# A change to a kernel

A Trainium2 kernel in raw Bass for eight cores. Each change is traced through the code before it is run; then its result is given, and at the end why.

## The inputs

From the reference program:

~~~python
kernel_name = 'mk_xattn_ffn_d1_seqx_r2_7c7620'
~~~

The reference program's inputs, by name, type and shape, before any split over the cores:

~~~text
x: float32 [4, 2048, 512]
ctx_1024: float32 [4, 77, 512]
fside_Bx16xSxS2_0: float32 [4, 16, 2048, 77]
L0_xattn_wq_w: float32 [512, 512]
L0_xattn_wk_w: float32 [512, 512]
L0_xattn_wv_w: float32 [512, 512]
L0_xattn_proj_w: float32 [512, 512]
L0_xattn_proj_b: float32 [512]
L0_ffn_w_fc: float32 [2048, 512]
L0_ffn_b_fc: float32 [2048]
L0_ffn_w_proj: float32 [512, 2048]
L0_ffn_b_proj: float32 [512]
~~~

## The kernel

This version passes the check below. Parts that the changes do not touch are left out, as marked.

~~~python
from contextlib import ExitStack
import numpy as np
import concourse.bass as bass
from concourse import mybir
ALU = mybir.AluOpType
ACT = mybir.ActivationFunctionType
AX_X = mybir.AxisListType.X
F32 = mybir.dt.float32
F32R = mybir.dt.float32r
BF16 = mybir.dt.bfloat16
I32 = mybir.dt.int32
CORES = 8
P = 128
HEADS = 16
EPS = 1e-5
BLOCK = 32
M_BITS = 3
EXPONENT = 0x7F800000
TINY = 2.0 ** -126
MAGIC = 1.5 * 2.0 ** (23 - M_BITS)
def at_least(eng, sem, value):
    if value > 0:
        eng.wait_ge(sem, value)
def xattn_ffn(nc, x, ctx_t, bias, wq, wk, wv, wp, proj_b, w_fc, b_fc, w_proj, b_proj, out, b_scratch):
    S, D = x.shape
    KEYS = ctx_t.shape[1]
    F = w_fc.shape[0]
    DC, FC = D // P, F // P
    HD = D // HEADS
    HG = P // HD
    G = HEADS // HG
    GK = HG * KEYS
    SC = HEADS * KEYS
    HH = HEADS // 2
    NPT = -(-GK // P)
    PR = -(-GK // NPT)
    STARTS = [min(c * PR, GK - PR) for c in range(NPT)]
    VD = HD + 1
    GV = HG * VD
    TILES = S // P
    QT = 4
    NB, XB = F // BLOCK, D // BLOCK
    B_FC, B_PROJ, B_OUT, BS = 0, F // D, F // D + 1, F // D + 2
    BR = BS * D // P
    WCH = F // D
    WCHUNKS = 2 * (F // (WCH * P))
    assert TILES == 2 * QT and G == 4 and WCH == 4 and HG * HD == P and WCHUNKS == 8
    stack = ExitStack()
    with stack:
        def sb(name, shape, dt):
            return stack.enter_context(nc.sbuf_tensor(name, shape, dt))
        def sem(name):
            return stack.enter_context(nc.semaphore(name))
        def by_block(ap, n):
            return ap.rearrange("p (n k) -> p n k", n=n)
        def spread(ap, n, k):
            return ap.unsqueeze(2).to_broadcast([P, n, k])
        ident = sb("ident", [P, P], F32)
        ident_bf = sb("ident_bf", [P, P], BF16)
        wq_hi = sb("wq_hi", [P, DC, D], F32R)
        wq_lo = sb("wq_lo", [P, DC, D], F32R)
        wp_hi = sb("wp_hi", [P, DC, D], F32R)
        wp_lo = sb("wp_lo", [P, DC, D], F32R)
        wfc_t = sb("wfc_t", [P, DC, F], BF16)
        wpj_t = sb("wpj_t", [P, FC, D], BF16)
        keys_hi = sb("keys_hi", [P, G, GK], F32R)
        keys_lo = sb("keys_lo", [P, G, GK], F32R)
        pairs = sb("pairs", [P, G * NPT * (GV + P)], F32)
        vals = pairs[:, 0:G * NPT * GV].rearrange("p (g c n) -> p g c n", g=G, c=NPT)
        prob_t = pairs[:, G * NPT * GV:].rearrange("p (g n) -> p g n", g=G)
        x_all = sb("x_all", [P, TILES, D], F32)
        pick = sb("pick", [P, BS, P], BF16)
        b_rows = sb("b_rows", [P, D], BF16)
        ctx_sb = sb("ctx_sb", [P, DC, KEYS], F32)
        v_rows = sb("v_rows", [P, HEADS, VD], F32)
        bias_in = sb("bias_in", [P, 2, SC], F32)
        xn = sb("xn", [P, QT, D], F32)
        xn_hi = sb("xn_hi", [P, DC, QT * P], F32R)
        xn_lo = sb("xn_lo", [P, DC, QT * P], F32R)
        q_hi = sb("q_hi", [P, 2, G, QT * P], F32R)
        q_lo_first = sb("q_lo_first", [P, G, QT, P], F32R)
        prob = sb("prob", [P, 2, SC], F32)
        o_rows = sb("o_rows", [P, D], F32)
        o_hi = sb("o_hi", [P, G, P], F32R)
        o_lo = sb("o_lo", [P, G, P], F32R)
# ... lines 86 to 121 left out
        psum = stack.enter_context(nc.psum_tensor("psum", [P, 8 * 512], F32))
        banks = psum[:].rearrange("p (b n) -> p b n", b=8)
        bank = [banks[:, b, :] for b in range(8)]
        TP_BANKS, AV_BANK, TO_BANK, PJ_BANK = (5, 4), 6, 4, 5
        K_BANK, V_BANK = 4, 6
        T1_BANKS = (0, 1, 2, 3, 4, 5, 6, 7)
        T3_BANKS, D_BANKS, T4_BANK = (0, 1, 0, 5) + (0,) * (TILES - 4), (4, 5), 6
        av = banks[:, AV_BANK:AV_BANK + 2, 0:2 * GV].rearrange("p b (h v) -> p b h v", v=VD)
        ident_zero, ident_ready, zeroed = sem("ident_zero"), sem("ident_ready"), sem("zeroed")
        x_loaded = [sem(f"x_loaded{t}") for t in range(TILES)]
        wq_loaded = [sem(f"wq_loaded{i}") for i in range(2)]
        wk_loaded, wv_loaded, wp_loaded = sem("wk_loaded"), sem("wv_loaded"), sem("wp_loaded")
        ctx_loaded, b_loaded = sem("ctx_loaded"), sem("b_loaded")
        b_hi_ready, b_rest_ready, b_mid_ready = sem("b_hi_ready"), sem("b_rest_ready"), sem("b_mid_ready")
        pick_steps = sem("pick_steps")
        b_lo_ready, b_stored, b_rows_ready = sem("b_lo_ready"), sem("b_stored"), sem("b_rows_ready")
        bias_loaded = [sem(f"bias_loaded{i}") for i in range(2)]
        vals_placed = sem("vals_placed")
        wq_hi_ready, wq_lo_ready = sem("wq_hi_ready"), sem("wq_lo_ready")
        wp_hi_ready, wp_lo_ready = sem("wp_hi_ready"), sem("wp_lo_ready")
        k_done, keys_hi_ready, keys_lo_ready = sem("k_done"), sem("keys_hi_ready"), sem("keys_lo_ready")
        v_done, v_rows_ready = sem("v_done"), sem("v_rows_ready")
        ln1_stats, ln1_moments, ln1_ve, ln1_rstd = sem("ln1_stats"), sem("ln1_moments"), sem("ln1_ve"), sem("ln1_rstd")
        xn_ready, t1_done, xn_hi_ready, xn_lo_ready = sem("xn_ready"), sem("t1_done"), sem("xn_hi_ready"), sem("xn_lo_ready")
        q_done, q_hi_ready, q_lo_ready = sem("q_done"), sem("q_hi_ready"), sem("q_lo_ready")
        s_done, biased, max_ready, exp_ready = sem("s_done"), sem("biased"), sem("max_ready"), sem("exp_ready")
        t2_done, prob_t_ready, av_done = sem("t2_done"), sem("prob_t_ready"), sem("av_done")
# ... lines 149 to 153 left out
        wchunk_sum, wchunk_q, wchunk_t, wchunk_out = sem("wchunk_sum"), sem("wchunk_q"), sem("wchunk_t"), sem("wchunk_out")
# ... lines 155 to 157 left out
        x_sum, xq_ready, t3_done, xq_t_ready = sem("x_sum"), sem("xq_ready"), sem("t3_done"), sem("xq_t_ready")
        u_done, gelu_ready, h_sum_pool = sem("u_done"), sem("gelu_ready"), sem("h_sum_pool")
        h_amax, h_exp, h_mag, h_sum = sem("h_amax"), sem("h_exp"), sem("h_mag"), sem("h_sum")
        hq_ready, t4_done, hq_t_ready = sem("hq_ready"), sem("t4_done"), sem("hq_t_ready")
        d_done, y_ready, y_stored = sem("d_done"), sem("y_ready"), sem("y_stored")
        Q_AT = {1: (0, 1), 2: (2, 3)}
        W_AT = {t: (t,) for t in range(TILES)}
        WQ_AT = {1: (2,), 2: (3, 4), 3: (5,), 4: (6,), 5: (7,)}
        NORM_AT = {4: (0,), 5: (1,)}
        PREP_AT = {6: (0, 1), 7: (2,)}
        WARM_UP = 48
        DVE_PARTS = [(0, 1)] * (TILES - 1) + [(0, 1, 2, 3)]
        POOL_PARTS = [(2, 3)] * (TILES - 1) + [()]
        def parts_before(parts, t, k):
            return sum(len(p) for p in parts[:t]) + parts[t].index(k)
        def chunks_before(step):
            return sum(len(c) for s, c in W_AT.items() if s < step)
        runs = []
        for c in range(NPT):
            i = STARTS[c] if c == 0 else STARTS[c - 1] + PR
            while i < STARTS[c] + PR:
                h, k = divmod(i, KEYS)
# ... lines 180 to 184 left out
        def _(sp):
            def load_x(t):
                sp.dma_start(x_all[:, t, :], x[t * P:(t + 1) * P, :]).then_inc(x_loaded[t], 16)
            def load_weight(dst, src, loaded):
                sp.dma_start(dst, src.rearrange("(r p) d -> p r d", p=P)).then_inc(loaded, 16)
            def load_b(src, first, n):
                rows = slice(first * (D // P), (first + n) * (D // P))
                sp.dma_start(b_raw[rows], src.rearrange("(r n) -> r n", n=P)).then_inc(b_loaded, 16)
            def place_b():
                sp.wait_ge(b_lo_ready, 1)
                sp.dma_start(b_scratch.rearrange("t (r n) -> r t n", n=P), b_terms).then_inc(b_stored, 16)
                sp.wait_ge(b_stored, 16)
                sp.wait_ge(zeroed, 8)
                sp.dma_start(b_rows[0:3 * BS, :], b_scratch.rearrange("t (s n) -> (t s) n", n=D)).then_inc(b_rows_ready, 16)
            def load_bias(t):
                at_least(sp, biased, 2 * (t - 1))
                sp.dma_start(bias_in[:, t % 2, :], bias[t * P:(t + 1) * P, :]).then_inc(bias_loaded[t % 2], 16)
            def load_chunk(c):
                at_least(sp, wchunk_q, c - 1)
                if c < WCHUNKS // 2:
                    src = w_fc[c * WCH * P:(c + 1) * WCH * P, :].rearrange("(r p) d -> p r d", p=P)
                    dst = hid[:, c % 2, :].rearrange("p (r d) -> p r d", r=WCH)
                else:
                    r = c - WCHUNKS // 2
                    src, dst = w_proj[r * P:(r + 1) * P, :], hid[:, c % 2, :]
                sp.dma_start(dst, src).then_inc(wchunk_loaded[c % 2], 16)
            def place_values():
                sp.wait_ge(v_rows_ready, 1)
                sp.wait_ge(zeroed, 7)
                for c, r, k, n, h in runs:
                    src = v_rows[k:k + n].rearrange("k (g h) v -> k g h v", h=HG)[:, :, h, :]
                    sp.dma_start(vals[r:r + n, :, c, h * VD:(h + 1) * VD], src).then_inc(vals_placed, 16)
            for t in range(QT):
                load_x(t)
            load_weight(ctx_sb[:], ctx_t, ctx_loaded)
            load_b(b_fc, B_FC, F // D)
            load_b(proj_b, B_PROJ, 1)
            load_b(b_proj, B_OUT, 1)
            load_weight(wk_raw, wk, wk_loaded)
            for i in range(2):
                part = slice(i * (D // 2), (i + 1) * (D // 2))
                load_weight(wq_raw[:, :, part], wq[:, part], wq_loaded[i])
            for t in range(QT, TILES):
# ... lines 228 to 239 left out
            for t in range(TILES):
                sp.wait_ge(y_ready, t + 1)
                sp.dma_start(out[t * P:(t + 1) * P, :], x_all[:, t, :]).then_inc(y_stored, 16)
            sp.wait_ge(y_stored, 16 * TILES)
        @block.gpsimd
        def _(pool):
            nc.gpsimd.memset(eps[:], EPS).then_inc(zeroed, 1)
            nc.gpsimd.memset(neg_half[:], -0.5).then_inc(zeroed, 1)
            nc.gpsimd.memset(neg_one[:], -1.0).then_inc(zeroed, 1)
            nc.gpsimd.memset(ident[:], 0.0).then_inc(ident_zero, 1)
            nc.gpsimd.memset(ident_bf[:], 0.0).then_inc(ident_zero, 1)
            pool.wait_ge(ident_zero, 2)
            for m in (ident, ident_bf):
                nc.gpsimd.affine_select(out=m[:], in_=m[:], compare_op=ALU.not_equal, fill=1.0, base=0,
                                        pattern=[[-1, P]], channel_multiplier=1).then_inc(ident_ready, 1)
            def rstd1(pair):
                tiles = slice(pair * 2, (pair + 1) * 2)
                pool.wait_ge(ln1_moments, (pair + 1) * 2)
                nc.gpsimd.tensor_tensor(ve1[:, tiles], mv1[:, tiles, 1], eps[:], ALU.add).then_inc(ln1_ve, 1)
                pool.wait_ge(ln1_ve, pair + 1)
                nc.gpsimd.tensor_tensor(rs1[:, tiles], ve1[:, tiles], neg_half[:], ALU.pow).then_inc(ln1_rstd, 1)
            def quantize_weights(c):
                w, magic = by_block(hid[:, c % 2, :], NB), spread(hmag[:, c % 2, :], NB, BLOCK)
                pool.wait_ge(wchunk_mag, c + 1)
                nc.gpsimd.tensor_tensor(w, w, magic, ALU.add).then_inc(wchunk_sum, 1)
                at_least(pool, wchunk_t, 2 * (c - 1))
                pool.wait_ge(wchunk_sum, c + 1)
                nc.gpsimd.tensor_tensor(by_block(hq[:, c % 2, :], NB), w, magic, ALU.subtract).then_inc(wchunk_q, 1)
            def place_pick():
                nc.gpsimd.memset(pick[:], 0.0).then_inc(pick_steps, 1)
                for term in range(3):
                    pool.wait_ge(pick_steps, term + 1)
                    nc.gpsimd.affine_select(out=pick[:], in_=pick[:], compare_op=ALU.not_equal, fill=1.0,
                                            base=-BS * term, pattern=[[-1, BS], [0, P]],
                                            channel_multiplier=1).then_inc(pick_steps, 1)
            def split_b():
                pool.wait_ge(b_loaded, 3 * 16)
                nc.gpsimd.tensor_copy(b_terms[:, 0, :], b_raw).then_inc(b_hi_ready, 1)
                pool.wait_ge(b_hi_ready, 1)
                nc.gpsimd.tensor_tensor(b_rest, b_raw, b_terms[:, 0, :], ALU.subtract).then_inc(b_rest_ready, 1)
                pool.wait_ge(b_rest_ready, 1)
                nc.gpsimd.tensor_copy(b_terms[:, 1, :], b_rest).then_inc(b_mid_ready, 1)
                pool.wait_ge(b_mid_ready, 1)
                nc.gpsimd.tensor_tensor(b_terms[:, 2, :], b_rest, b_terms[:, 1, :], ALU.subtract).then_inc(b_lo_ready, 1)
            def rstd2(t):
                col = slice(t, t + 1)
                pool.wait_ge(ln2_moments, t + 1)
                nc.gpsimd.tensor_tensor(ve2[:, col], mv2[:, t, 1:2], eps[:, 0:1], ALU.add).then_inc(ln2_ve, 1)
                nc.gpsimd.tensor_tensor(nm2[:, col], mv2[:, t, 0:1], neg_one[:], ALU.mult)
                pool.wait_ge(ln2_ve, t + 1)
                nc.gpsimd.tensor_tensor(rs2[:, col], ve2[:, col], neg_half[:, 0:1], ALU.pow).then_inc(ln2_rstd, 1)
                pool.wait_ge(ln2_rstd, t + 1)
                nc.gpsimd.tensor_tensor(nmr2[:, col], nm2[:, col], rs2[:, col], ALU.mult).then_inc(ln2_scales, 1)
            def quantize_x(t):
                pool.wait_ge(x_sum, t + 1)
                at_least(pool, t3_done, t - 1)
                nc.gpsimd.tensor_tensor(by_block(xq[:, t % 2, :], XB), by_block(xn2[:, t % 2, :], XB),
                                        spread(xmag[:, t % 2, :], XB, BLOCK), ALU.subtract).then_inc(xq_ready, 1)
            rstd1(0)
            rstd1(1)
            nc.gpsimd.memset(keys_hi[:].bitcast(F32), 0.0).then_inc(zeroed, 1)
            nc.gpsimd.memset(keys_lo[:].bitcast(F32), 0.0).then_inc(zeroed, 1)
            nc.gpsimd.memset(v_rows[:], 1.0).then_inc(zeroed, 1)
            nc.gpsimd.memset(vals, 0.0).then_inc(zeroed, 1)
            nc.gpsimd.memset(b_rows[:], 0.0).then_inc(zeroed, 1)
            split_b()
            place_pick()
            rstd1(2)
            rstd1(3)
            quantize_weights(0)
            pool.wait_ge(wp_hi_ready, 1)
            nc.gpsimd.tensor_tensor(wp_lo[:], wp_raw, wp_hi[:].bitcast(F32), ALU.subtract).then_inc(wp_lo_ready, 1)
            quantize_weights(1)
            for t in range(TILES):
                for s in PREP_AT.get(t, ()):
                    quantize_x(s)
                for c in WQ_AT.get(t, ()):
                    quantize_weights(c)
                if t >= 2:
                    rstd2(t - 2)
            def hidden_sums(t):
                pool.wait_ge(h_mag, t + 1)
                for k in POOL_PARTS[t]:
                    rows = by_block(hid_slot[t % 3][:, k * D:(k + 1) * D], XB)
                    nc.gpsimd.tensor_tensor(rows, rows, spread(hmag[:, t % 2, k * XB:(k + 1) * XB], XB, BLOCK),
                                            ALU.add).then_inc(h_sum_pool, 1)
            def quantize_hidden(t):
                at_least(pool, t4_done, 2 * (t - 1))
                for k in range(4):
                    if k in DVE_PARTS[t]:
                        pool.wait_ge(h_sum, parts_before(DVE_PARTS, t, k) + 1)
                    else:
                        pool.wait_ge(h_sum_pool, parts_before(POOL_PARTS, t, k) + 1)
                    part = slice(k * D, (k + 1) * D)
                    nc.gpsimd.tensor_tensor(by_block(hq[:, t % 2, part], XB), by_block(hid_slot[t % 3][:, part], XB),
                                            spread(hmag[:, t % 2, k * XB:(k + 1) * XB], XB, BLOCK),
                                            ALU.subtract).then_inc(hq_ready, 1)
# ... lines 337 to 345 left out
        def _(act):
            def evacuate_xn(t):
                act.wait_ge(t1_done, t + 1)
                at_least(act, q_done, t // QT * G)
                cols = slice(t % QT * P, (t % QT + 1) * P)
                nc.scalar.copy(xn_hi[:, :, cols], bank[T1_BANKS[t]].rearrange("p (c n) -> p c n", c=DC)
                               ).then_inc(xn_hi_ready, 1)
            def evacuate_q(half, g, b):
                act.wait_ge(q_done, half * G + g + 1)
                nc.scalar.copy(q_hi[:, half, g, :], bank[b]).then_inc(q_hi_ready, 1)
            def exponentials(t, first, groups):
                for g in range(first, first + groups):
                    act.wait_ge(max_ready, 2 * t + g // 2 + 1)
                    for h in range(g * HG, (g + 1) * HG):
                        part = prob[:, t % 2, h * KEYS:(h + 1) * KEYS]
                        last = nc.scalar.activation(part, part, ACT.Exp, bias=nmx[:, t % 2, h:h + 1])
                    last.then_inc(exp_ready, 1)
            def evacuate_probs(t, g):
                if g == 0:
                    at_least(act, av_done, 2 * t)
                act.wait_ge(t2_done, G * t + g + 1)
                nc.scalar.copy(prob_t[0:PR, g, :], bank[TP_BANKS[g % 2]][0:PR, 0:NPT * P]).then_inc(prob_t_ready, 1)
            def evacuate_o(t):
                act.wait_ge(to_done, t + 1)
                at_least(act, pj_done, t)
                nc.scalar.copy(o_hi[:].rearrange("p a b -> p (a b)"), bank[TO_BANK]).then_inc(o_hi_ready, 1)
            def evacuate_weights(c):
                for hf in range(2):
                    act.wait_ge(wchunk_t, 2 * c + hf + 1)
                    src = bank[2 + hf].bitcast(BF16)
                    if c < WCHUNKS // 2:
                        act.wait_ge(v_done, 1)
                        dst = wfc_t[:].rearrange("p k (c r m) -> p c r k m", r=WCH, m=P)[:, c, 2 * hf:2 * hf + 2]
                        src = src.rearrange("p (r k m) -> p r k m", r=2, k=DC)
                    else:
                        act.wait_ge(wp_lo_ready, 1)
                        r = c - WCHUNKS // 2
                        dst = wpj_t[:, hf * (FC // 2):(hf + 1) * (FC // 2), r * P:(r + 1) * P]
                        src = src.rearrange("p (k m) -> p k m", m=P)
                    nc.scalar.copy(dst, src).then_inc(wchunk_out, 1)
            def normalize2(t):
                act.wait_ge(ln2_scales, t + 1)
                at_least(act, xq_ready, t - 1)
                nc.scalar.activation(xn2[:, t % 2, :], x_all[:, t, :], ACT.Identity, bias=nmr2[:, t:t + 1],
                                     scale=rs2[:, t:t + 1]).then_inc(xn2_ready, 1)
            def evacuate_xq(t):
                act.wait_ge(t3_done, t + 1)
                at_least(act, u_done, 4 * (t - 1))
                nc.scalar.copy(xq_t[:, t % 2].rearrange("p a b -> p (a b)"),
                               bank[T3_BANKS[t]].bitcast(BF16)[:, 0:D]).then_inc(xq_t_ready, 1)
            def gelu(t, k):
                part = hid_slot[t % 3][:, k * D:(k + 1) * D]
                act.wait_ge(u_done, 4 * t + k + 1)
                at_least(act, hq_ready, 4 * (t - 2))
                nc.scalar.activation(part, bank[k], ACT.Gelu).then_inc(gelu_ready, 1)
            def evacuate_hq(t, hf):
                act.wait_ge(t4_done, 2 * t + hf + 1)
                at_least(act, d_done, t - 1)
                nc.scalar.copy(hq_t[:, t % 2, hf * (FC // 2):(hf + 1) * (FC // 2), :].rearrange("p a b -> p (a b)"),
                               bank[T4_BANK + hf].bitcast(BF16)).then_inc(hq_t_ready, 1)
            def upper_wq(i):
                part = slice(i * (D // 2), (i + 1) * (D // 2))
                act.wait_ge(wq_loaded[i], 16)
                nc.scalar.copy(wq_hi[:, :, part], wq_raw[:, :, part]).then_inc(wq_hi_ready, 1)
# ... lines 410 to 414 left out
            for h in range(HG):
                rows = slice(h * HD, (h + 1) * HD)
                nc.scalar.mul(keys_hi[rows, :, h * KEYS:(h + 1) * KEYS],
                              bank[K_BANK][rows, 0:GK].rearrange("p (g k) -> p g k", g=G),
                              float(HD) ** -0.5).then_inc(keys_hi_ready, 1)
            upper_wq(1)
            evacuate_q(0, 0, 0)
# ... lines 422 to 490 left out
        def _(dve):
            def moments1(pair):
                tiles = (2 * pair, 2 * pair + 1)
                for t in tiles:
                    dve.wait_ge(x_loaded[t], 16)
                    nc.vector.bn_stats(st1[:, t, :], x_all[:, t, :]).then_inc(ln1_stats, 1)
                for t in tiles:
                    dve.wait_ge(ln1_stats, t + 1)
                    nc.vector.bn_aggr(mv1[:, t, :], st1[:, t, :]).then_inc(ln1_moments, 1)
            def normalize1(t):
                dve.wait_ge(ln1_rstd, t // 2 + 1)
                at_least(dve, t1_done, t - QT + 1)
                nc.vector.tensor_scalar(xn[:, t % QT, :], x_all[:, t, :], mv1[:, t, 0:1], rs1[:, t:t + 1],
                                        ALU.subtract, ALU.mult).then_inc(xn_ready, 1)
            def lower_xn(t):
                cols = slice(t % QT * P, (t % QT + 1) * P)
                dve.wait_ge(xn_hi_ready, t + 1)
                nc.vector.tensor_tensor(xn_lo[:, :, cols], bank[T1_BANKS[t]].rearrange("p (c n) -> p c n", c=DC),
                                        xn_hi[:, :, cols].bitcast(F32), ALU.subtract).then_inc(xn_lo_ready, 1)
            def lower_wq(i):
                part = slice(i * (D // 2), (i + 1) * (D // 2))
                dve.wait_ge(wq_hi_ready, i + 1)
                nc.vector.tensor_tensor(wq_lo[:, :, part], wq_raw[:, :, part], wq_hi[:, :, part].bitcast(F32),
                                        ALU.subtract).then_inc(wq_lo_ready, 1)
            def lower_q(half, g, b):
                dve.wait_ge(q_hi_ready, half * G + g + 1)
                nc.vector.tensor_tensor(q_lo[half][:, g], bank[b].rearrange("p (t n) -> p t n", n=P),
                                        q_hi[:, half, g, :].bitcast(F32).rearrange("p (t n) -> p t n", n=P),
                                        ALU.subtract).then_inc(q_lo_ready, 1)
            def bias_added(t, hf):
                cols = slice(hf * HH * KEYS, (hf + 1) * HH * KEYS)
                dve.wait_ge(bias_loaded[t % 2], 16 * (t // 2 + 1))
                dve.wait_ge(s_done, 2 * t + hf + 1)
                at_least(dve, t2_done, G * (t - 1))
                nc.vector.tensor_tensor(prob[:, t % 2, cols].rearrange("p (g n) -> p g n", g=2),
                                        banks[:, 2 * hf:2 * hf + 2, 0:GK],
                                        bias_in[:, t % 2, cols].rearrange("p (g n) -> p g n", g=2),
                                        ALU.add).then_inc(biased, 1)
            def maxima(t, hf):
                cols = slice(hf * HH * KEYS, (hf + 1) * HH * KEYS)
                dve.wait_ge(biased, 2 * t + hf + 1)
                nc.vector.tensor_reduce(nmx[:, t % 2, hf * HH:(hf + 1) * HH],
                                        prob[:, t % 2, cols].rearrange("p (h k) -> p h k", h=HH),
                                        AX_X, ALU.max, negate=True).then_inc(max_ready, 1)
            def normalize_o(t):
                dve.wait_ge(av_done, 2 * t + 2)
                sums = rz[:].rearrange("p (b h) -> p b h", b=2)
                nc.vector.reciprocal(sums, av[:, :, :, HD]).then_inc(rz_ready, 1)
                dve.wait_ge(rz_ready, t + 1)
                at_least(dve, to_done, t)
                if t == 0:
                    dve.wait_ge(b_stored, 16)
                nc.vector.tensor_tensor(o_rows[:].rearrange("p (b h d) -> p b h d", b=2, h=HH), av[:, :, :, 0:HD],
                                        sums.unsqueeze(3).to_broadcast([P, 2, HH, HD]), ALU.mult).then_inc(o_ready, 1)
            def lower_o(t):
                dve.wait_ge(o_hi_ready, t + 1)
                nc.vector.tensor_tensor(o_lo[:].rearrange("p a b -> p (a b)"), bank[TO_BANK],
                                        o_hi[:].rearrange("p a b -> p (a b)").bitcast(F32),
                                        ALU.subtract).then_inc(o_lo_ready, 1)
            def residual(t):
                dve.wait_ge(pj_done, t + 1)
                nc.vector.tensor_tensor(x_all[:, t, :], bank[PJ_BANK], x_all[:, t, :], ALU.add).then_inc(x2_ready, 1)
            def weight_maxima(c, hf):
                half = slice(hf * (F // 2), (hf + 1) * (F // 2))
                dve.wait_ge(wchunk_loaded[c % 2], 16 * (c // 2 + 1))
                nc.vector.tensor_reduce(ham[:, hf * (NB // 2):(hf + 1) * (NB // 2)], by_block(hid[:, c % 2, half], NB // 2),
                                        AX_X, ALU.max, apply_absolute_value=True).then_inc(wchunk_amax, 1)
            def scale_weights(c):
                dve.wait_ge(wchunk_amax, 2 * c + 2)
                nc.vector.tensor_scalar(hexp, ham[:].bitcast(I32), EXPONENT, None,
                                        ALU.bitwise_and).then_inc(wchunk_exp, 1)
                dve.wait_ge(wchunk_exp, c + 1)
                at_least(dve, wchunk_q, c - 1)
                nc.vector.tensor_scalar(hmag[:, c % 2, :], ham[:], TINY, MAGIC,
                                        ALU.max, ALU.mult).then_inc(wchunk_mag, 1)
            def stats2(t):
                dve.wait_ge(x2_ready, t + 1)
                nc.vector.bn_stats(st2[:, t, :], x_all[:, t, :]).then_inc(ln2_stats, 1)
            def moments2(t):
                dve.wait_ge(ln2_stats, t + 1)
                nc.vector.bn_aggr(mv2[:, t, :], st2[:, t, :]).then_inc(ln2_moments, 1)
            def maxima_x(t):
                dve.wait_ge(xn2_ready, t + 1)
                nc.vector.tensor_reduce(xam[:, t % 2, :], by_block(xn2[:, t % 2, :], XB), AX_X, ALU.max,
                                        apply_absolute_value=True).then_inc(x_amax, 1)
            def exponents_x(t):
                dve.wait_ge(x_amax, t + 1)
                nc.vector.tensor_scalar(xex[:, t % 2, :], xam[:, t % 2, :].bitcast(I32), EXPONENT, None,
                                        ALU.bitwise_and).then_inc(x_exp, 1)
            def constants_x(t):
                dve.wait_ge(x_exp, t + 1)
                nc.vector.tensor_scalar(xmag[:, t % 2, :], xex[:, t % 2, :].bitcast(F32), TINY, MAGIC, ALU.max,
                                        ALU.mult).then_inc(x_mag, 1)
            def sums_x(t):
                dve.wait_ge(x_mag, t + 1)
                rows = by_block(xn2[:, t % 2, :], XB)
                nc.vector.tensor_tensor(rows, rows, spread(xmag[:, t % 2, :], XB, BLOCK), ALU.add).then_inc(x_sum, 1)
            def maxima_h(t, hf):
                half = slice(hf * (F // 2), (hf + 1) * (F // 2))
                dve.wait_ge(gelu_ready, 4 * t + 2 * hf + 2)
                nc.vector.tensor_reduce(ham[:, hf * (NB // 2):(hf + 1) * (NB // 2)],
                                        by_block(hid_slot[t % 3][:, half], NB // 2), AX_X, ALU.max,
                                        apply_absolute_value=True).then_inc(h_amax, 1)
            def exponents_h(t):
                dve.wait_ge(h_amax, 2 * t + 2)
                nc.vector.tensor_scalar(hexp, ham[:].bitcast(I32), EXPONENT, None,
                                        ALU.bitwise_and).then_inc(h_exp, 1)
            def constants_h(t):
                dve.wait_ge(h_exp, t + 1)
                nc.vector.tensor_scalar(hmag[:, t % 2, :], ham[:], TINY, MAGIC, ALU.max,
                                        ALU.mult).then_inc(h_mag, 1)
            def sums_h(t, k):
                dve.wait_ge(h_mag, t + 1)
                rows = by_block(hid_slot[t % 3][:, k * D:(k + 1) * D], XB)
                nc.vector.tensor_tensor(rows, rows, spread(hmag[:, t % 2, k * XB:(k + 1) * XB], XB, BLOCK),
                                        ALU.add).then_inc(h_sum, 1)
            def result(t):
                dve.wait_ge(d_done, t + 1)
                nc.vector.tensor_tensor(x_all[:, t, :], bank[D_BANKS[t % 2]], x_all[:, t, :], ALU.add).then_inc(y_ready, 1)
            for pair in range(QT // 2):
                moments1(pair)
# ... lines 612 to 699 left out
            for t in range(1, TILES + 3):
# ... lines 701 to 730 left out
                if t >= TILES:
                    result(t - 3)
        @block.tensor
        def _(pe):
            def transpose_xn(t):
                pe.wait_ge(xn_ready, t + 1)
                for c in range(DC):
                    last = nc.tensor.transpose(bank[T1_BANKS[t]][:, c * P:(c + 1) * P], xn[:, t % QT, c * P:(c + 1) * P], ident[:])
                last.then_inc(t1_done, 1)
            def queries(half, g, b):
                pe.wait_ge(xn_hi_ready, (half + 1) * QT)
                if half == 0:
                    pe.wait_ge(xn_lo_ready, g + 1)
                out_rows = slice(g * P, (g + 1) * P)
                for c in range(DC):
                    nc.tensor.matmul(bank[b], wq_hi[:, c, out_rows], xn_hi[:, c, :], start=c == 0, stop=False)
                pe.wait_ge(xn_lo_ready, (half + 1) * QT)
                for c in range(DC):
                    nc.tensor.matmul(bank[b], wq_hi[:, c, out_rows], xn_lo[:, c, :], start=False, stop=False)
                if half == 0:
                    pe.wait_ge(wq_lo_ready, g * 2 // G + 1)
                for c in range(DC):
                    last = nc.tensor.matmul(bank[b], wq_lo[:, c, out_rows], xn_hi[:, c, :], start=False, stop=c == DC - 1)
                last.then_inc(q_done, 1)
            def scores(t, hf):
                half, i = t // QT, t % QT
                rows = slice(i * P, (i + 1) * P)
                at_least(pe, biased, 2 * (t - 1) + hf + 1)
                if hf == 1:
                    at_least(pe, wchunk_out, 2 * chunks_before(t - 1))
                pe.wait_ge(q_lo_ready, 2 * G if half else 2 * hf + 2 if t == 0 else G if t < 3 else G + 2)
                for g in (2 * hf, 2 * hf + 1):
                    dst = bank[g][:, 0:GK]
                    nc.tensor.matmul(dst, q_hi[:, half, g, rows], keys_hi[:, g, :], start=True, stop=False)
                    nc.tensor.matmul(dst, q_hi[:, half, g, rows], keys_lo[:, g, :], start=False, stop=False)
                    last = nc.tensor.matmul(dst, q_lo[half][:, g, i], keys_hi[:, g, :], start=False, stop=True)
                last.then_inc(s_done, 1)
            def transpose_probs(t, g):
                pe.wait_ge(exp_ready, G * t + g + 1)
                if g == 0:
                    at_least(pe, x2_ready, t - 1)
                elif g == 1:
                    at_least(pe, o_lo_ready, t)
                else:
                    pe.wait_ge(prob_t_ready, G * t + g - 1)
                for c in range(NPT):
                    first = g * GK + STARTS[c]
                    last = nc.tensor.transpose(bank[TP_BANKS[g % 2]][0:PR, c * P:(c + 1) * P],
                                               prob[:, t % 2, first:first + PR], ident[:])
                last.then_inc(t2_done, 1)
            def products(t, g):
                if g == 0:
                    at_least(pe, o_ready, t)
                pe.wait_ge(prob_t_ready, G * t + g + 1)
                dst = bank[AV_BANK + g // 2][:, g % 2 * GV:(g % 2 + 1) * GV]
                for c in range(NPT):
                    last = nc.tensor.matmul(dst, prob_t[0:PR, g, c * P:(c + 1) * P], vals[0:PR, g, c, :],
                                            start=c == 0, stop=c == NPT - 1)
                if g % 2:
                    last.then_inc(av_done, 1)
            def transpose_o(t):
                pe.wait_ge(o_ready, t + 1)
                for g in range(G):
                    last = nc.tensor.transpose(bank[TO_BANK][:, g * P:(g + 1) * P], o_rows[:, g * P:(g + 1) * P], ident[:])
                last.then_inc(to_done, 1)
            def project_upper(t):
                pe.wait_ge(o_hi_ready, t + 1)
                at_least(pe, x2_ready, t)
                nc.tensor.matmul(bank[PJ_BANK], pick[:, B_PROJ, :], b_rows[:], start=True, stop=False)
                for g in range(G):
                    nc.tensor.matmul(bank[PJ_BANK], o_hi[:, g, :], wp_hi[:, g, :], start=False, stop=False)
                    nc.tensor.matmul(bank[PJ_BANK], o_hi[:, g, :], wp_lo[:, g, :], start=False, stop=False)
            def project_lower(t):
                pe.wait_ge(o_lo_ready, t + 1)
                for g in range(G):
                    last = nc.tensor.matmul(bank[PJ_BANK], o_lo[:, g, :], wp_hi[:, g, :], start=False, stop=g == G - 1)
                last.then_inc(pj_done, 1)
            def transpose_weights(c):
                pe.wait_ge(wchunk_q, c + 1)
                for hf in range(2):
                    at_least(pe, wchunk_out, 2 * (c - 1) + hf + 1)
                    for i in range(FC // 2):
                        m = hf * (FC // 2) + i
                        last = nc.tensor.transpose(bank[2 + hf].bitcast(BF16)[:, i * P:(i + 1) * P],
                                                   hq[:, c % 2, m * P:(m + 1) * P], ident_bf[:])
                    last.then_inc(wchunk_t, 1)
            def transpose_xq(t):
                pe.wait_ge(xq_ready, t + 1)
                if t >= 2:
                    pe.wait_ge(xq_t_ready, t)
                    if T3_BANKS[t] == 0:
                        pe.wait_ge(gelu_ready, 4 * (t - 1) + 1)
                    else:
                        pe.wait_ge(x2_ready, TILES)
                for c in range(DC):
                    last = nc.tensor.transpose(bank[T3_BANKS[t]].bitcast(BF16)[:, c * P:(c + 1) * P],
                                               xq[:, t % 2, c * P:(c + 1) * P], ident_bf[:])
                last.then_inc(t3_done, 1)
            def hidden(t, k):
                at_least(pe, gelu_ready, 4 * (t - 1) + k + 1)
                nc.tensor.matmul(bank[k], pick[:, B_FC + k, :], b_rows[:], start=True, stop=False)
                for c in range(DC):
                    last = nc.tensor.matmul(bank[k], xq_t[:, t % 2, c, :], wfc_t[:, c, k * D:(k + 1) * D],
                                            start=False, stop=c == DC - 1)
                last.then_inc(u_done, 1)
            def transpose_hq(t, hf):
                pe.wait_ge(hq_ready, 4 * t + 2 * hf + 2)
                at_least(pe, hq_t_ready, 2 * (t - 1) + hf + 1)
                for i in range(FC // 2):
                    m = hf * (FC // 2) + i
                    last = nc.tensor.transpose(bank[T4_BANK + hf].bitcast(BF16)[:, i * P:(i + 1) * P],
                                               hq[:, t % 2, m * P:(m + 1) * P], ident_bf[:])
                last.then_inc(t4_done, 1)
            def second_product(t, hf):
                if hf == 0:
                    at_least(pe, y_ready, t - 1)
                    nc.tensor.matmul(bank[D_BANKS[t % 2]], pick[:, B_OUT, :], b_rows[:], start=True, stop=False)
                pe.wait_ge(hq_t_ready, 2 * t + hf + 1)
                for c in range(hf * (FC // 2), (hf + 1) * (FC // 2)):
                    last = nc.tensor.matmul(bank[D_BANKS[t % 2]], hq_t[:, t % 2, c, :], wpj_t[:, c, :],
                                            start=False, stop=c == FC - 1)
                if hf == 1:
                    last.then_inc(d_done, 1)
            pe.wait_ge(ident_ready, 2)
            for i in range(WARM_UP):
                nc.tensor.transpose(bank[V_BANK].bitcast(BF16)[:, 0:P], ident_bf[:], ident_bf[:])
            for t in range(QT):
                transpose_xn(t)
            pe.wait_ge(ctx_loaded, 16)
            pe.wait_ge(wk_loaded, 16)
            for g in range(G):
                for c in range(DC):
                    last = nc.tensor.matmul(bank[K_BANK][:, g * KEYS:(g + 1) * KEYS], wk_raw[:, c, g * P:(g + 1) * P],
                                            ctx_sb[:, c, :], start=c == 0, stop=c == DC - 1)
            last.then_inc(k_done, 1)
# ... lines 866 to 869 left out
            for c in range(DC):
                last = nc.tensor.matmul(bank[V_BANK][0:KEYS, :], ctx_sb[:, c, :], wv_raw[:, c, :],
                                        start=c == 0, stop=c == DC - 1)
            last.then_inc(v_done, 1)
# ... lines 874 to 890 left out
            for t in range(TILES):
                if t >= 1:
                    if t + 1 < TILES:
                        scores(t + 1, 0)
                        transpose_probs(t, 0)
                if t == 0:
                    pe.wait_ge(vals_placed, 16 * len(runs))
                    pe.wait_ge(xn_lo_ready, TILES)
                elif t + 1 < TILES:
                    scores(t + 1, 1)
                    transpose_probs(t, 1)
                else:
                    pe.wait_ge(biased, 2 * TILES)
                    pe.wait_ge(wchunk_out, 2 * (WCHUNKS - 1))
                    pe.wait_ge(xq_t_ready, 1)
                    hidden(0, 0)
                    transpose_probs(t, 0)
                    hidden(0, 1)
                    transpose_probs(t, 1)
                    hidden(0, 2)
                    hidden(0, 3)
                products(t, 0)
                if t == 0:
                    products(t, 1)
                transpose_probs(t, 2)
                transpose_probs(t, 3)
                if t >= 1:
                    products(t, 1)
                products(t, 2)
                products(t, 3)
                if t + 1 < TILES:
                    pe.wait_ge(biased, 2 * (t + 2))
                else:
                    pe.wait_ge(gelu_ready, 4)
                    transpose_xq(1)
                for g in Q_AT.get(t, ()):
                    queries(1, g, g % 2)
                for c in W_AT.get(t, ()):
                    transpose_weights(c)
                if t >= 1:
                    pe.wait_ge(wp_lo_ready, 1)
                    pe.wait_ge(b_rows_ready, 16)
                    pe.wait_ge(pick_steps, 4)
                    project_upper(t - 1)
                    project_lower(t - 1)
                if t == TILES - 2:
                    transpose_xq(0)
                transpose_o(t)
            for t in range(1, TILES + 2):
                if t == 2:
                    transpose_hq(0, 0)
                    transpose_hq(0, 1)
                if t < TILES:
                    pe.wait_ge(xq_t_ready, t + 1)
                    hidden(t, 0)
                    hidden(t, 1)
                if 2 < t < TILES:
                    transpose_hq(t - 2, 0)
                if t < TILES:
                    if t == 1:
                        project_upper(TILES - 1)
                        project_lower(TILES - 1)
                        transpose_xq(t + 1)
                        pe.wait_ge(wchunk_out, 2 * WCHUNKS)
                    hidden(t, 2)
                    hidden(t, 3)
                if t > 2:
                    transpose_hq(t - 2, 1)
                if 1 < t < TILES - 1:
                    transpose_xq(t + 1)
                if t >= 2:
                    second_product(t - 2, 0)
                if t in (TILES - 1, TILES):
                    transpose_hq(t - 1, 0)
                if t >= 2:
                    second_product(t - 2, 1)
def build_program(shapes):
    nc = bass.Bass("TRN2", target_bir_lowering=False)
    args = [nc.dram_tensor(name, shape, F32, kind="ExternalInput").ap() for name, shape in shapes]
    out = nc.dram_tensor("out", shapes[0][1], F32, kind="ExternalOutput").ap()
    (terms,), (hidden_terms,) = shapes[7][1], shapes[9][1]
    b_scratch = nc.dram_tensor("b_scratch", (3, hidden_terms + 2 * terms), BF16, kind="Internal").ap()
    xattn_ffn(nc, *args, out, b_scratch)
    return nc
def kernel(x, ctx_1024, fside_Bx16xSxS2_0, L0_xattn_wq_w, L0_xattn_wk_w, L0_xattn_wv_w, L0_xattn_proj_w,
# ... lines 976 to 979 left out
    parts = CORES // batches
    rows = length // parts
    whole = {"wq": np.asarray(L0_xattn_wq_w).T, "wk": np.asarray(L0_xattn_wk_w).T,
             "wv": np.asarray(L0_xattn_wv_w).T, "wp": np.asarray(L0_xattn_proj_w).T,
# ... lines 984 to 987 left out
    for core in range(CORES):
        b, part = core // parts, slice(core % parts * rows, (core % parts + 1) * rows)
        maps.append({"x": np.ascontiguousarray(x[b, part]), "ctx_t": np.ascontiguousarray(ctx[b].T),
                     "bias": np.ascontiguousarray(bias[b, :, part].transpose(1, 0, 2).reshape(rows, -1)), **whole})
    order = ["x", "ctx_t", "bias", "wq", "wk", "wv", "wp", "proj_b", "w_fc", "b_fc", "w_proj", "b_proj"]
    nc = build_program([(name, maps[0][name].shape) for name in order])
# ... lines 994 to 996 left out
~~~

## The check

Each version is built for the chip and then run in the instruction-level simulator with its race detector on. The run must end, and the outputs must be finite and agree with the reference within bounds. A version can fail by a data race, a semaphore race, a deadlock, NaN or inf, wrong values, a read of memory that it has not written, or a refusal by the build. The simulator fills memory that was never written with NaN and refuses most reads of bytes that still belong to an earlier tile.

## Change 1, to the kernel above

~~~diff
--- before.py
+++ after.py
@@ -69,8 +69,8 @@
         vals = pairs[:, 0:G * NPT * GV].rearrange("p (g c n) -> p g c n", g=G, c=NPT)
         prob_t = pairs[:, G * NPT * GV:].rearrange("p (g n) -> p g n", g=G)
         x_all = sb("x_all", [P, TILES, D], F32)
-        pick = sb("pick", [P, BS, P], BF16)
-        b_rows = sb("b_rows", [P, D], BF16)
+        ones = sb("ones", [P, P], BF16)
+        b_rows = sb("b_rows", [P, 2, D], BF16)
         ctx_sb = sb("ctx_sb", [P, DC, KEYS], F32)
         v_rows = sb("v_rows", [P, HEADS, VD], F32)
         bias_in = sb("bias_in", [P, 2, SC], F32)
@@ -133,7 +133,7 @@
         wk_loaded, wv_loaded, wp_loaded = sem("wk_loaded"), sem("wv_loaded"), sem("wp_loaded")
         ctx_loaded, b_loaded = sem("ctx_loaded"), sem("b_loaded")
         b_hi_ready, b_rest_ready, b_mid_ready = sem("b_hi_ready"), sem("b_rest_ready"), sem("b_mid_ready")
-        pick_steps = sem("pick_steps")
+        ones_ready = sem("ones_ready")
         b_lo_ready, b_stored, b_rows_ready = sem("b_lo_ready"), sem("b_stored"), sem("b_rows_ready")
         bias_loaded = [sem(f"bias_loaded{i}") for i in range(2)]
         vals_placed = sem("vals_placed")
@@ -195,7 +195,9 @@
                 sp.dma_start(b_scratch.rearrange("t (r n) -> r t n", n=P), b_terms).then_inc(b_stored, 16)
                 sp.wait_ge(b_stored, 16)
                 sp.wait_ge(zeroed, 8)
-                sp.dma_start(b_rows[0:3 * BS, :], b_scratch.rearrange("t (s n) -> (t s) n", n=D)).then_inc(b_rows_ready, 16)
+                slots = [(k, 0, B_FC + k) for k in range(F // D)] + [(0, 1, B_PROJ), (1, 1, B_OUT)]
+                for i, side, k in slots:
+                    sp.dma_start(b_rows[i * HD:i * HD + 3, side, :], b_scratch[:, k * D:(k + 1) * D]).then_inc(b_rows_ready, 16)
             def load_bias(t):
                 at_least(sp, biased, 2 * (t - 1))
                 sp.dma_start(bias_in[:, t % 2, :], bias[t * P:(t + 1) * P, :]).then_inc(bias_loaded[t % 2], 16)
@@ -265,13 +267,6 @@
                 at_least(pool, wchunk_t, 2 * (c - 1))
                 pool.wait_ge(wchunk_sum, c + 1)
                 nc.gpsimd.tensor_tensor(by_block(hq[:, c % 2, :], NB), w, magic, ALU.subtract).then_inc(wchunk_q, 1)
-            def place_pick():
-                nc.gpsimd.memset(pick[:], 0.0).then_inc(pick_steps, 1)
-                for term in range(3):
-                    pool.wait_ge(pick_steps, term + 1)
-                    nc.gpsimd.affine_select(out=pick[:], in_=pick[:], compare_op=ALU.not_equal, fill=1.0,
-                                            base=-BS * term, pattern=[[-1, BS], [0, P]],
-                                            channel_multiplier=1).then_inc(pick_steps, 1)
             def split_b():
                 pool.wait_ge(b_loaded, 3 * 16)
                 nc.gpsimd.tensor_copy(b_terms[:, 0, :], b_raw).then_inc(b_hi_ready, 1)
@@ -302,8 +297,8 @@
             nc.gpsimd.memset(v_rows[:], 1.0).then_inc(zeroed, 1)
             nc.gpsimd.memset(vals, 0.0).then_inc(zeroed, 1)
             nc.gpsimd.memset(b_rows[:], 0.0).then_inc(zeroed, 1)
+            nc.gpsimd.memset(ones[:], 1.0).then_inc(ones_ready, 1)
             split_b()
-            place_pick()
             rstd1(2)
             rstd1(3)
             quantize_weights(0)
@@ -793,10 +788,14 @@
                 for g in range(G):
                     last = nc.tensor.transpose(bank[TO_BANK][:, g * P:(g + 1) * P], o_rows[:, g * P:(g + 1) * P], ident[:])
                 last.then_inc(to_done, 1)
+            def start_bias(dst, i, side):
+                rows = slice(i * HD, (i + 1) * HD)
+                nc.tensor.matmul(dst, ones[rows, :], b_rows[rows, side, :], start=True, stop=False,
+                                 tile_position=(i * HD, 0))
             def project_upper(t):
                 pe.wait_ge(o_hi_ready, t + 1)
                 at_least(pe, x2_ready, t)
-                nc.tensor.matmul(bank[PJ_BANK], pick[:, B_PROJ, :], b_rows[:], start=True, stop=False)
+                start_bias(bank[PJ_BANK], 0, 1)
                 for g in range(G):
                     nc.tensor.matmul(bank[PJ_BANK], o_hi[:, g, :], wp_hi[:, g, :], start=False, stop=False)
                     nc.tensor.matmul(bank[PJ_BANK], o_hi[:, g, :], wp_lo[:, g, :], start=False, stop=False)
@@ -826,9 +825,14 @@
                     last = nc.tensor.transpose(bank[T3_BANKS[t]].bitcast(BF16)[:, c * P:(c + 1) * P],
                                                xq[:, t % 2, c * P:(c + 1) * P], ident_bf[:])
                 last.then_inc(t3_done, 1)
+            def start_hidden(t):
+                at_least(pe, gelu_ready, 4 * t)
+                for k in range(4):
+                    start_bias(bank[k], k, 0)
+            def start_second(t):
+                at_least(pe, y_ready, t - 1)
+                start_bias(bank[D_BANKS[t % 2]], 1, 1)
             def hidden(t, k):
-                at_least(pe, gelu_ready, 4 * (t - 1) + k + 1)
-                nc.tensor.matmul(bank[k], pick[:, B_FC + k, :], b_rows[:], start=True, stop=False)
                 for c in range(DC):
                     last = nc.tensor.matmul(bank[k], xq_t[:, t % 2, c, :], wfc_t[:, c, k * D:(k + 1) * D],
                                             start=False, stop=c == DC - 1)
@@ -842,9 +846,6 @@
                                                hq[:, t % 2, m * P:(m + 1) * P], ident_bf[:])
                 last.then_inc(t4_done, 1)
             def second_product(t, hf):
-                if hf == 0:
-                    at_least(pe, y_ready, t - 1)
-                    nc.tensor.matmul(bank[D_BANKS[t % 2]], pick[:, B_OUT, :], b_rows[:], start=True, stop=False)
                 pe.wait_ge(hq_t_ready, 2 * t + hf + 1)
                 for c in range(hf * (FC // 2), (hf + 1) * (FC // 2)):
                     last = nc.tensor.matmul(bank[D_BANKS[t % 2]], hq_t[:, t % 2, c, :], wpj_t[:, c, :],
@@ -903,6 +904,7 @@
                     pe.wait_ge(biased, 2 * TILES)
                     pe.wait_ge(wchunk_out, 2 * (WCHUNKS - 1))
                     pe.wait_ge(xq_t_ready, 1)
+                    start_hidden(0)
                     hidden(0, 0)
                     transpose_probs(t, 0)
                     hidden(0, 1)
@@ -929,8 +931,8 @@
                     transpose_weights(c)
                 if t >= 1:
                     pe.wait_ge(wp_lo_ready, 1)
-                    pe.wait_ge(b_rows_ready, 16)
-                    pe.wait_ge(pick_steps, 4)
+                    pe.wait_ge(b_rows_ready, 6 * 16)
+                    pe.wait_ge(ones_ready, 1)
                     project_upper(t - 1)
                     project_lower(t - 1)
                 if t == TILES - 2:
@@ -942,6 +944,10 @@
                     transpose_hq(0, 1)
                 if t < TILES:
                     pe.wait_ge(xq_t_ready, t + 1)
+                    start_hidden(t)
+                if t > 2:
+                    start_second(t - 2)
+                if t < TILES:
                     hidden(t, 0)
                     hidden(t, 1)
                 if 2 < t < TILES:
@@ -958,6 +964,8 @@
                     transpose_hq(t - 2, 1)
                 if 1 < t < TILES - 1:
                     transpose_xq(t + 1)
+                if t == 2:
+                    start_second(0)
                 if t >= 2:
                     second_product(t - 2, 0)
                 if t in (TILES - 1, TILES):
~~~

### Trace

1. Hunks in order.
- `pick` [P,BS,P] gives way to `ones` [P,P]; `b_rows` grows to [P,2,D].
- Semaphore `pick_steps` gives way to `ones_ready`.
- `place_b`: one DMA into 18 rows becomes six DMAs of 3 rows, all incrementing `b_rows_ready`.
- Pool: `place_pick` goes; a memset of `ones` comes before `split_b`.
- PE: `start_bias` is a K=32 matmul at `tile_position=(i * HD, 0)`, used in `project_upper` (bank 5).
- `start_hidden(t)` (banks 0-3) and `start_second(t)` (banks 4/5) take over the bias matmuls and waits of `hidden` and `second_product`.
- The waits at t>=1 become `b_rows_ready` 96 and `ones_ready` 1.
- Call sites: before `hidden(0, 0)`, at the top of each late step, and before `second_product(0, 0)`.

2. Sizes. A bank is 512 fp32 and takes a D-wide product. G=4 with 16 heads gives HG=4; `HG * HD == P` gives HD=32, D=512; WCH=4 gives F=2048; TILES=8. Per partition `pick` took 1536 B and `ones` takes 256; `b_rows` goes from 1024 to 2048. The total falls by 256 B.

3. Are the bias rows written correctly? `slots` gives (0,0,0),(1,0,1),(2,0,2),(3,0,3),(0,1,4),(1,1,5). Sources are `b_scratch[:, k * D:(k + 1) * D]`, [3,512]; the scratch is 3 x 3072, so k=5 ends at 3072. Destinations are rows 0-2, 32-34, 64-66 and 96-98, with leading dim 3 on both sides. The order b_fc (0-3), proj_b (4), b_proj (5) matches B_FC, B_PROJ and B_OUT.

4. Memset against the six DMAs: the increments of `zeroed` are three constants, `keys_hi` 4, `keys_lo` 5, `v_rows` 6, `vals` 7, `b_rows` 8. The wait `sp.wait_ge(zeroed, 8)` precedes all six, and `b_stored` 16 covers the scratch. The six destinations are disjoint.

5. Can `b_rows_ready` be met early? Six DMAs contribute 16 each, 96 in all, and the only wait is for 6 * 16. The Trainium skill's DMA page warns that an intermediate count says nothing about which transfer has landed; here only the full sum is waited for, so every transfer has landed.

6. Stale rows: does the K=32 product read anything unwritten? `ones[rows, :]` is fully set to 1.0 and `b_rows[rows, side, :]` has 3 data rows and 29 zero rows. For (1,1) rows 32-63 hold B_OUT at 32-34. Each output is the sum of the three terms, as `pick` selected. First use is `project_upper(0)` in iteration t=1, directly after both waits; `start_hidden(0)` is in t=7, behind them on the same queue. No gap there.

7. Operand legality. Both operands start at 0, 32, 64 or 96, the row position matches, and the output starts at partition 0, so column 0 is right. M=128, N=512, one bank, bf16. The TensorE page lists 32-row tiles at those positions. `start=True` clears the bank over all four quadrants because M=128.

8. Different row tiles into one bank are the PSUM page's hazard. `start_hidden` issues rows 0, 32, 64, 96 to banks 0, 1, 2, 3: four banks. `start_second` follows with row 32 into bank 4 or 5. Each bank is next written by a full K=128 product, which shares the row group of its start. TensorE matmuls start and complete in program order. No pair of separate row tiles from `start_hidden` and `start_second` meets in one bank.

9. Moved write in the first loop, t=7. Waits before `start_hidden(0)`: `biased` 16 (score reads of banks 0-3 done), `wchunk_out` 14 (chunks 0-6 out of banks 2-3), `xq_t_ready` 1 (xq of tile 0 out of bank 0). Does anything write banks 0-3 before `hidden(0, 3)`? Only `transpose_probs` at banks 5 and 4. Chunk 7 uses banks 2-3 later, after `pe.wait_ge(gelu_ready, 4)`. The early starts survive.

10. Late loop, banks 0-3. Removed wait: `gelu_ready` 4(t-1)+k+1; new wait: 4t, which equals the old k=3 value and is stricter for the rest.
- t=1: waits for 4, already met in the first loop; `xq_t_ready` 2 frees bank 1. `transpose_xq(2)` goes to bank 0 after `hidden(1, 0)`, with its own wait of `gelu_ready` 5; banks 2-3 keep their starts.
- t=3: waits for 12; `transpose_xq(4)` to bank 0 comes after `hidden(3, 3)`.
- t=7: waits for 28, and no further xq transpose follows.
Pending starts are not cleared, and ACT has finished reading.

11. Late loop, banks 4/5. t=2: `transpose_xq(3)` uses bank 5, then `start_second(0)` uses bank 4, at the old point. t=3: `start_second(1)` writes bank 5 with no `y_ready` wait, since t-1=0. Is bank 5 free? `pe.wait_ge(xq_t_ready, 4)` at the top of step 3 means that xq 3 has been evacuated, and `x2_ready` 8 was waited for before that transpose. t=4: `start_second(2)` waits for `y_ready` 1, the reader of bank 4 for tile 0. t=9: `start_second(7)` waits for `y_ready` 6, result 5, the last reader of bank 5. Between start and product only banks 6, 7 and 0-3 are written. `second_product(t, 0)` accumulates with `start=False` onto the bias, and each tile has exactly one start: tile 0 at t=2, tiles 1-7 at t=3-9.

12. Can the earlier waits close a cycle? `start_hidden(t)` needs gelu(t-1,3), whose PE producer is `hidden(t-1, 3)` in the previous step. It now precedes `transpose_hq(t-2, 0)`, so an ACT order with `evacuate_hq(t-2, 0)` ahead of gelu(t-1,2) would deadlock. The ACT order is left out. The slot wait of gelu(t-1), `hq_ready` 4(t-3), needs pool's quantize of tile t-4, which waits only for `t4_done` 2(t-5); that count comes from earlier steps.

13. `start_second(t-2)` needs result(t-4), whose `d_done` comes from step t-2. The printed DVE tail puts `result(t - 3)` in step t for t>=8, so result(5) is in DVE step 8, while PE step 9 needs it. For PE step 8, result(4) lies in left-out DVE lines. Matching earlier placement would leave one step of slack; DVE's gelu inputs then come from PE step t-1. No printed line forms a cycle.

14. Leftovers: every printed use of `pick` and `pick_steps` is replaced. Removing `place_pick` drops only its own waits. `ones_ready` has one increment and one wait. The `ones` memset neighbours the `b_rows` memset and `split_b`, which touch other buffers.

15. Weighing. No certain fault was found. The riskiest new access is `start_bias(bank[D_BANKS[t % 2]], 1, 1)` at step 3 into bank 5, closed by `xq_t_ready` 4 at the top of that step. The remaining doubt is the unprinted ACT and DVE order under the earlier waits, and the builder's acceptance of the row tile at 96. The forecast is a pass.

Verdict before the run: it passes the check (chance of passing: 80 in 100).

### Result

The version failed with a data race.

~~~text
PsumBankConflict: PSUM bank conflict (core 0): PE WRITE(psum) and the earlier Activation READ(psum) both use PSUM bank 2, partitions 0-31, and nothing orders them: the earlier instruction is Activation instruction #215 and engine PE is only synchronized with Activation instructions through #214.
Prior Instruction I-747 : ACT TensorCopy out=[dt.bfloat16@wpj_t_set+384:[[8192, 128], [512, 8], [1, 128]]] in=[dt.bfloat16@psum_set+2048:[[8192, 128], [1, 1024]]]  update:S[wchunk_out]++1
Current Instruction I-2485 :  PE Matmult out=[dt.float32@psum_set+1024:[[4096, 128], [1, 512]]] in=[dt.bfloat16@b_rows_set+65536:[[1024, 32], [1, 512]], dt.bfloat16@ones_set+8192:[[128, 32], [1, 128]]] start_tensor_calc=True stop_tensor_calc=False tile_size=(32, 128) tile_position=(64, 0) 
~~~

## Trying a fix

The message names `start_bias(bank[2], 2, 0)`: PE writes at fp32 offset 1024, which is bank 2, with tile position (64, 0). The earlier ACT read starts at bf16 offset 2048, the same bank, and writes `wpj_t` at 384 = 3 * 128. That makes r = 3, c = 7, hf = 0: `evacuate_weights(7)`. Chunk 7 is transposed in iteration 7, after `hidden(0, 3)`. In late step 1 the change's top call `start_hidden(t)` writes banks 2 and 3 before `pe.wait_ge(wchunk_out, 2 * WCHUNKS)`, behind which `hidden(1, 2)` and `hidden(1, 3)` formerly wrote them. `gelu_ready` 4 and `xq_t_ready` 2 do not cover that read. Bank 3 has the same slip. Both starts need the count 16; starting them after the existing wait avoids an earlier wait against the unprinted ACT order.

~~~diff
--- before.py
+++ after.py
@@ -826,7 +826,7 @@
                                                xq[:, t % 2, c * P:(c + 1) * P], ident_bf[:])
                 last.then_inc(t3_done, 1)
-            def start_hidden(t):
+            def start_hidden(t, ks=range(4)):
                 at_least(pe, gelu_ready, 4 * t)
-                for k in range(4):
+                for k in ks:
                     start_bias(bank[k], k, 0)
             def start_second(t):
@@ -945,5 +945,5 @@
                 if t < TILES:
                     pe.wait_ge(xq_t_ready, t + 1)
-                    start_hidden(t)
+                    start_hidden(t, range(2 if t == 1 else 4))
                 if t > 2:
                     start_second(t - 2)
@@ -959,4 +959,5 @@
                         transpose_xq(t + 1)
                         pe.wait_ge(wchunk_out, 2 * WCHUNKS)
+                        start_hidden(t, range(2, 4))
                     hidden(t, 2)
                     hidden(t, 3)
~~~

In step 1 banks 0 and 1 start at the top, and banks 2 and 3 start after all 16 chunk evacuations, just before their products. Each bank still gets one start per tile, and no wait moves earlier. Later steps are behind that wait on the PE queue. What remains is a deadlock that the race hid: `start_hidden(t)` waits for `gelu_ready` 4 * t ahead of `transpose_hq(t - 2, 0)`, and the ACT order is unprinted. A pass is more likely. Chance of passing: 80 in 100.

The patched version passed the check.

The run confirms the cure: banks 2 and 3 at step 1 now start behind the chunk evacuations, and the deadlock that the forecast feared did not occur; the patched version was not run on a chip. It gives up the early start of those two banks for tile 1. "Both starts need the count 16" is false: bank 2's evacuation raises `wchunk_out` to 15, and only bank 3 needs 16. The existing wait covers both.

## Why change 1 failed

The rule is the PSUM page's in the Trainium skill: a TensorE write beside a ScalarE read of one bank and quadrant raises `PSUM_COLLISION` and corrupts the read. A wait that orders the write after the read must therefore stand before the write, on the reader's own semaphore or on one whose count can only come after the read has finished. In the passing kernel the bias matmul sat inside `hidden`, behind `pe.wait_ge(wchunk_out, 2 * WCHUNKS)`; at the new place PE's last wait on that semaphore was for 14. An early start would also overwrite the transposed weights. Chip: not run.

The trace in hindsight. Step 10 is false at t=1 in "ACT has finished reading": for banks 2-3 nothing shows it. It compared the new `gelu_ready` count only with the one removed from `hidden`, and so took gelu as the sole earlier reader of banks 2 and 3. Step 9 had noted that "Chunk 7 uses banks 2-3 later, after `pe.wait_ge(gelu_ready, 4)`", which itself shows that this count cannot cover the chunk's evacuation. Step 9 closed tile 0's starts and never carried chunk 7 forward to tile 1's.

Step 10 weighed the wait inside the removed block but not the one at the call site, between `hidden(t, 1)` and `hidden(t, 2)`, which the moved starts for k=2 and 3 cross.

Step 15 ranked bank 5 as riskiest; its `xq_t_ready` 4 argument holds. Its doubt about the order under the earlier waits was settled by the patched version, which ended and passed. Step 12 is false in saying that pool's quantize "waits only for `t4_done` 2(t-5)": `quantize_hidden` also waits for `h_sum` or `h_sum_pool`, though the failure does not turn on this.

To carry over. When a PSUM write is moved earlier out of a helper, list every wait at the call sites that it crosses, and for each bank find the last reader, other helpers' included, and the count that covers it at the new place.
